# A change to a kernel

A Trainium2 kernel in raw Bass. Each change is traced through the code before it is run; then its result is given, and at the end why.

## The inputs

From the reference program:

~~~python
kernel_name = 'mk_lm_tower_d1_tok_ids1024_r4_5d1fcb'
~~~

The reference program's inputs, by name, type and shape:

~~~text
x: int32 [16, 128]
L0_tok_embedding: float32 [8000, 256]
L0_attn_ln_w: float32 [256]
L0_attn_ln_b: float32 [256]
L0_attn_W_in: float32 [1024, 256]
L0_attn_conv_w: float32 [512, 4]
L0_attn_conv_b: float32 [512]
L0_attn_W_xproj: float32 [48, 512]
L0_attn_W_dt: float32 [512, 16]
L0_attn_b_dt: float32 [512]
L0_attn_A_log: float32 [512, 16]
L0_attn_Dskip: float32 [512]
L0_attn_W_out: float32 [256, 512]
L0_ffn_router_w: float32 [8, 256]
L0_ffn_w1: float32 [8, 1024, 256]
L0_ffn_b1: float32 [8, 1024]
L0_ffn_w2: float32 [8, 256, 1024]
L0_ffn_b2: float32 [8, 256]
~~~

## The kernel

This version passes the check below. Parts that the changes do not touch are left out, as marked.

~~~python
from contextlib import ExitStack
import concourse.bass as bass
from concourse import mybir
ALU = mybir.AluOpType
ACT = mybir.ActivationFunctionType
F32 = mybir.dt.float32
F32R = mybir.dt.float32r
I32 = mybir.dt.int32
U32 = mybir.dt.uint32
AX_X = mybir.AxisListType.X
class Chain:
    def __init__(self, eng, sem):
        self.eng, self.sem, self.base, self.local = eng, sem, 0, 0
    def then(self, ins):
        ins.then_inc(self.sem, 1)
        self.local += 1
    def settle(self):
        self.eng.wait_ge(self.sem, self.base + self.local)
    def enter(self, turn, per_turn):
        self.start, self.per_turn = self.base + self.local, per_turn
        self.base, self.local = self.start + turn * per_turn, 0
    def leave(self, turns):
        assert self.local == self.per_turn, (self.local, self.per_turn)
        self.base, self.local = self.start + turns * self.per_turn, 0
def tower_kernel(nc, ids, emb_w, ln_w, ln_b, w_in, conv_w, conv_b, w_xp, w_dt, b_dt, a_log, d_skip,
                 w_out, w_router, w1, b1, w2, b2, out):
    P = 128
    VOCAB, C = emb_w.shape
    L, SEQS = ids.shape
    NTOK = SEQS * L
    DI = w_out.shape[0]
    NS = a_log.shape[1]
    R = w_dt.shape[0]
    PR = w_xp.shape[1]
    TAPS = conv_w.shape[1]
    E, _, H = w1.shape
    KC, ND, KH = C // P, DI // P, H // P
    GT = 4
    NG = SEQS // GT
    GW = GT * L
    TOPK = 2
    TILES = (TOPK * NTOK + E * (P - 1)) // P
    BANK = 512
    HB = H // BANK
    EPS = 1e-5
    A_LOG_MAX = 84.0
    CSL = 4
    ABK = 2
    LOADS = 13
    HALF = 64
    HIGH = -(1 << 12)
    assert L == P and PR == R + 2 * NS and TILES % 2 == 1 and ND == CSL == GT and GW == BANK
    c_dram = nc.dram_tensor("c_rows", [NG * NS, GW], F32).ap()
    x2_dram = nc.dram_tensor("expert_in", [NTOK, C], F32).ap()
    sum_dram = nc.dram_tensor("sums", [NTOK + P, C], F32).ap()
    ctx = ExitStack()
    with ctx:
        def sb(name, shape, dt=F32):
            return ctx.enter_context(nc.sbuf_tensor(name, shape, dt))
        def sem(name):
            return ctx.enter_context(nc.semaphore(name))
        ident = sb("ident", [P, P])
        before = sb("before", [P, P])
# ... lines 64 to 96 left out
        xt = sb("xt", [P, 2, C])
        xT = sb("xT", [P, KC * P])
        hact = sb("hact", [P, H])
        hT = sb("hT", [P, KH * P])
        yt = sb("yt", [P, 2, C])
# ... lines 102 to 105 left out
        WORDS = 160 * 256
        arena = sb("arena", [P, WORDS])
        at = [0]
        def carve(*shape):
            size = 1
            for n in shape:
                size *= n
            v = arena[:, at[0]:at[0] + size]
            at[0] += size
            assert at[0] <= WORDS, at
            if len(shape) == 2:
                v = v.rearrange("p (a b) -> p a b", b=shape[1])
            elif len(shape) == 3:
                v = v.rearrange("p (a b c) -> p a b c", b=shape[1], c=shape[2])
            return v
        xconv = carve(NG, ND, GW)
        zgate = carve(NG, ND, GW)
        dt_sb = carve(NG, ND, GW)
        wxp_sb = carve(ND, P)
        wdt_sb = carve(DI)
        wout_sb = carve(ND, C)
        lnw_sb = carve(KC)
        lnb_sb = carve(KC)
        convw_sb = carve(ND, TAPS)
        convb_sb = carve(ND)
        bdt_sb = carve(ND)
        a_sb = carve(ND, NS)
        dskip_sb = carve(ND)
        dtu = carve(ND, GW)
        x1tmp = carve(2, C)
        x2 = carve(GT, C)
        x1 = x2
        front_at = at[0]
        win_sb = carve(KC, 2 * DI)
        xnT = carve(KC, GW)
        conv_acc = carve(ND, GW)
        sp_e = carve(ND, GW)
        sp_t = dtu
        sp_r = carve(ND, GW)
        at[0] = front_at
        h_buf = carve(ND, GW)
        dbu = carve(ND, GW)
        g_buf = carve(ND, GW)
        c_bc = carve(CSL, GW)
        yg = carve(ND, GW)
        x2T = hact[:, :]
        proj_hi = yt[:, :, :].rearrange("p k c -> p (k c)")
        projT = xt[:, :, :].rearrange("p k c -> p (k c)")
        xn4 = hact[:, :].rearrange("p (j c) -> p j c", c=C)
        xnT = hT[:, :].rearrange("p (c t) -> p c t", t=GW)
        assert GT * KC * P == H
        at[0] = 0
        w1_sb = carve(E, KC, H)
        w2_sb = carve(E, KH, C)
        assert KC * H == KH * C == ND * GW and E == 2 * NG
        b1_bc = carve(E, H)
        b2_bc = h_res[:, 0:E, :]
# ... lines 163 to 187 left out
        slot_f = carve(TOPK, SEQS)
        slot_i = carve(TOPK, SEQS).bitcast(I32)
        slot_a = carve(TOPK, SEQS).bitcast(I32)
        slot_b = carve(TOPK, SEQS).bitcast(I32)
        a_f = carve(TOPK, SEQS)
        b_f = carve(TOPK, SEQS)
        unused = carve(TILES)
        picked = carve(TOPK, SEQS, E)
        psum = [ctx.enter_context(nc.psum_tensor(f"bank{b}", [P, BANK], F32)) for b in range(8)]
        y_ps, a_ps, b_ps, o_ps = psum[0:ND], psum[4:4 + ABK], psum[6], psum[7]
        rank_ps, count_ps, order_ps = psum[3], psum[4], psum[5]
        up_ps, turn_ps, xturn_ps, down_ps = psum[0:2], psum[2:4], psum[6], psum[7]
        names = """ids_in weights_in setup_done ids_clean rows_clear a_bounded a_exp a_neg
            var1_ready rstd1_ready var2_ready rstd2_ready xn_ready xnT_ready in_ready step_ready
            conv_started conv_done xconv_ready zgate_ready proj_ready c_stored step_read step_logged dt_ready dt2_ready split_ready c_kept
            pool_turns dve_turns dtu_ready decay_ready b_ready dbu_ready scan_ready g_ready g_used y_ready yg_ready mix_ready
            h2_ready var3_ready rstd3_ready x2_ready x2_stored h2_stored x2_turned x2T_ready logits_ready
            logits_read mixer_done shifted expo_ready hot_ready ranks_ready order_ready onehots_ready lists_ready warmed
            bias_in experts_ready from_ready xt_turned xT_ready up_ready biased hact_ready hid_turned
            hT0_ready hT1_ready down_ready yt_ready to_ready yt_added yt_free out_stored zero_stored
            dve_chain act_chain pool_chain""".split()
        s = {n: sem(n) for n in names}
        emb_in = [sem(f"emb_in{g}") for g in range(3)]
        c_in = [sem(f"c_in{k}") for k in range(CSL)]
        e_in = [sem(f"expert_in{e}") for e in range(E)]
        x_in = [sem(f"xt_in{k}") for k in range(2)]
        def bc(ap, axis, *shape):
            return ap.unsqueeze(axis).broadcast_to([P, *shape])
        def seqs(ap):
            return ap.rearrange("p (s t) -> p s t", t=L)
        TURN0, TURN1, TURN2 = 5, 8, 11
        xz_ps, turned_ps, proj_ps = psum[0:ND], psum[ND:ND + KC], psum[6]
        step_ps = [psum[7], psum[6], psum[4], psum[5]]
        X_AT, Z_AT, IN, STEP = KC, KC + ND, KC + 2 * ND, 1 + ND
        block = ctx.enter_context(nc.Block())
        @block.sync
        def _(sp):
            sp.dma_start(id_raw[:, :], ids).then_inc(s["ids_in"], 16)
            loads = [
                (lnw_sb, ln_w.rearrange("(k p) -> p k", p=P)), (lnb_sb, ln_b.rearrange("(k p) -> p k", p=P)),
                (win_sb, w_in.rearrange("(k p) e -> p k e", p=P)),
                (convw_sb, conv_w.rearrange("(k p) t -> p k t", p=P)),
# ... lines 230 to 239 left out
            for dst, src in loads:
                sp.dma_start(dst, src, allow_slow_non_contiguous=True).then_inc(s["weights_in"], 16)
            sp.wait_ge(s["setup_done"], 1)
            sp.dma_start(sum_dram[NTOK:NTOK + P, :], zero_row[:, :]).then_inc(s["zero_stored"], 16)
            sp.sem_inc(s["c_kept"], 1)
            with sp.Fori(0, NG) as g:
                sp.wait_ge(s["proj_ready"], g + 1)
                sp.dma_start(c_dram[bass.ts(g, NS), :], projT[R + NS:PR, :]).then_inc(s["c_stored"], 16)
                sp.wait_ge(s["c_stored"], g * 16 + 16)
                sp.sem_inc(s["c_kept"], 1)
            sp.wait_ge(s["c_stored"], 16 * NG)
            sp.wait_ge(s["dt_ready"], 1 + NG * ND // 2)
            sp.wait_ge(s["dt2_ready"], 1 + NG * ND // 2)
            def load_c(q, k):
                sp.dma_start(c_bc[:, k, :], c_dram[bass.ds(q, 1), :].broadcast_to([P, GW])).then_inc(c_in[k], 16)
            for k in range(CSL):
                load_c(k, k)
            def next_c(m, k):
                q = m * CSL + k
                sp.wait_ge(s["g_ready"], ND + ND * (q - CSL + 1))
                load_c(q, k)
            def load_w1(e):
                sp.dma_start(w1_sb[:, e, :, :], w1[e].rearrange("(k p) h -> p k h", p=P)).then_inc(e_in[e], 16)
            def load_w2(e):
                sp.dma_start(w2_sb[:, e, :, :], w2[e].rearrange("(k p) c -> p k c", p=P)).then_inc(e_in[e], 16)
            MG = NS // CSL
# ... lines 266 to 301 left out
        def _(pool):
            chain = Chain(pool, s["pool_chain"])
            pool.sem_inc(s["yt_free"], 2)
            pool.sem_inc(s["dt_ready"], 1)
# ... lines 306 to 318 left out
            nc.gpsimd.affine_select(out=before[:, :], in_=before[:, :], compare_op=ALU.is_gt, fill=0.0,
                                    base=0, pattern=[[1, P]], channel_multiplier=-1).then_inc(s["setup_done"], 1)
            pool.wait_ge(s["ids_clean"], 1)
            def gather(g):
                for i in range(g * GT, g * GT + GT):
                    nc.gpsimd.indirect_dma_start(
                        out=h_res[:, i, :], out_offset=None, in_=emb_w,
                        in_offset=bass.IndirectOffsetOnAxis(ap=id_u[:, i:i + 1], axis=0)).then_inc(emb_in[min(g, 2)], 16)
            def inputs(g):
                pool.wait_ge(s["var1_ready"], g + 1)
                nc.gpsimd.tensor_tensor(rstdf[:, :], varf[:, :], power[:, 0:GT], ALU.pow).then_inc(s["rstd1_ready"], 1)
                pool.wait_ge(s["var2_ready"], g + 1)
                nc.gpsimd.tensor_tensor(rstdg[:, :], varg[:, :], power[:, 0:GT], ALU.pow).then_inc(s["rstd2_ready"], 1)
            def past():
                pool.sem_inc(s["pool_turns"], 1)
            def steps(g):
                for d in range(ND // 2):
                    k = d
                    pool.wait_ge(s["step_logged"], g * ND + d + 1)
                    past()
                    chain.then(nc.gpsimd.tensor_scalar(sp_t[:, k, :], sp_e[:, d, :], 1.0, -1.0, ALU.add, ALU.add))
                    chain.settle()
                    past()
                    chain.then(nc.gpsimd.tensor_tensor(sp_t[:, k, :], sp_e[:, d, :], sp_t[:, k, :], ALU.subtract))
                    chain.settle()
                    past()
                    chain.then(nc.gpsimd.tensor_tensor(sp_t[:, k, :], sp_t[:, k, :], dt_sb[:, g, d, :], ALU.add))
                    chain.settle()
                    past()
                    nc.gpsimd.tensor_tensor(dt_sb[:, g, d, :], sp_t[:, k, :], sp_r[:, d, :],
                                            ALU.add).then_inc(s["dt_ready"], 1)
            gather(0)
            gather(1)
# ... lines 352 to 360 left out
            steps(NG - 2)
            steps(NG - 1)
            pool.sem_inc(s["g_ready"], ND)
            def products(m):
                for k in range(CSL):
                    for d in range(ND):
                        u = (m * CSL + k) * ND + d
                        if d == 0:
                            pool.wait_ge(c_in[k], 16 * m + 16)
                        pool.wait_ge(s["scan_ready"], ABK + u + 1)
                        pool.wait_ge(s["g_used"], u + 1)
                        nc.gpsimd.tensor_tensor(g_buf[:, d, :], h_buf[:, d, :], c_bc[:, k, :],
                                                ALU.mult).then_inc(s["g_ready"], 1)
            def root(g):
                pool.wait_ge(s["var3_ready"], g + 1)
                nc.gpsimd.tensor_tensor(rstdh[:, :], varh[:, :], power[:, 0:GT], ALU.pow).then_inc(s["rstd3_ready"], 1)
            MG = NS // CSL
            with pool.Fori(0, MG) as m:
                products(m)
# ... lines 380 to 384 left out
            root(NG - 1)
            def load_x(i, k, turned=True):
                pool.wait_ge(s["from_ready"], i + 1)
                if turned:
                    pool.wait_ge(s["xt_turned"], i - 1)
                past()
                nc.gpsimd.indirect_dma_start(
                    out=xt[:, k, :], out_offset=None, in_=x2_dram,
                    in_offset=bass.IndirectOffsetOnAxis(ap=from_u[k][:, :], axis=0)).then_inc(x_in[k], 16)
            def add_y(i, k, first=False):
                pool.wait_ge(s["to_ready"], i + 1)
                pool.wait_ge(s["yt_ready"], i + 2)
                if not first:
                    pool.wait_ge(s["yt_added"], 16 * i)
                    pool.sem_inc(s["yt_free"], 1)
                past()
                nc.gpsimd.indirect_dma_start(
                    out=sum_dram, out_offset=bass.IndirectOffsetOnAxis(ap=to_u[k][:, :], axis=0),
                    in_=yt[:, k, :], in_offset=None, compute_op=ALU.add).then_inc(s["yt_added"], 16)
            pool.wait_ge(s["x2_stored"], 16 * NG)
            load_x(0, 0, False)
            load_x(1, 1, False)
            load_x(2, 0)
            pool.wait_ge(s["h2_stored"], 16 * NG)
            pool.wait_ge(s["zero_stored"], 16)
            load_x(3, 1)
            add_y(0, 0, True)
# ... lines 412 to 420 left out
        def _(act):
# ... lines 422 to 427 left out
            def store_post(g):
                act.wait_ge(s["h2_ready"], g * GT + GT)
                act.dma_start(sum_dram[bass.ts(g, GW), :].rearrange("(j p) c -> p j c", p=P),
                              h_res[:, bass.ts(g, GT), :]).then_inc(s["h2_stored"], 16)
                act.wait_ge(s["x2_ready"], g * GT + GT)
                act.dma_start(x2_dram[bass.ts(g, GW), :].rearrange("(j p) c -> p j c", p=P),
                              x2).then_inc(s["x2_stored"], 16)
            def turned(g):
                for c in range(KC):
                    act.wait_ge(s["in_ready"], g * IN + c + 1)
                    nc.scalar.activation(xnT[:, c, :], turned_ps[c][:, :], ACT.Identity,
                                         bias=lnb_sb[:, c:c + 1], scale=lnw_sb[:, c:c + 1]).then_inc(s["xnT_ready"], 1)
            def conv_starts(g):
                for d in range(ND):
                    if not (isinstance(g, int) and g == 0):
                        act.wait_ge(s["xconv_ready"], 1 + (g - 1) * ND + d + 1)
                    act.wait_ge(s["in_ready"], g * IN + X_AT + d + 1)
                    nc.scalar.activation(conv_acc[:, d, :], xz_ps[d][:, :], ACT.Identity,
                                         bias=convb_sb[:, d:d + 1],
                                         scale=convw_sb[:, d, TAPS - 1:TAPS]).then_inc(s["conv_started"], 1)
            def conv_outs(g):
                for d in range(ND):
                    act.wait_ge(s["conv_done"], g * ND + d + 1)
                    nc.scalar.activation(xconv[:, g, d, :], conv_acc[:, d, :],
                                         ACT.Silu).then_inc(s["xconv_ready"], 1)
            def gates(g):
                for d in range(ND):
                    act.wait_ge(s["in_ready"], g * IN + Z_AT + d + 1)
                    nc.scalar.activation(zgate[:, g, d, :], xz_ps[d][:, :],
                                         ACT.Silu).then_inc(s["zgate_ready"], 1)
            def projected(g):
                act.wait_ge(s["step_ready"], g * STEP + 1)
                act.wait_ge(s["split_ready"], 1 + 2 * g)
                act.wait_ge(s["c_kept"], 1 + g)
                nc.scalar.activation(projT, proj_ps[:, :], ACT.Copy).then_inc(s["proj_ready"], 1)
            def step_inputs(g):
                act.wait_ge(s["dt_ready"], 1 + g * (ND // 2))
                act.wait_ge(s["dt2_ready"], 1 + g * (ND // 2))
                for d in range(ND):
                    act.wait_ge(s["step_ready"], g * STEP + d + 2)
                    chain.then(nc.scalar.activation(sp_e[:, d, :], step_ps[d][:, :], ACT.Abs,
                                                    bias=bdt_sb[:, d:d + 1]))
                    nc.scalar.activation(sp_r[:, d, :], step_ps[d][:, :], ACT.Relu,
                                         bias=bdt_sb[:, d:d + 1]).then_inc(s["step_read"], 1)
            def steps(g):
                chain.settle()
                chain.then(nc.scalar.activation(sp_e, sp_e, ACT.Exp, scale=-1.0))
                chain.settle()
                for d in range(ND):
                    nc.scalar.activation(dt_sb[:, g, d, :], sp_e[:, d, :], ACT.Ln,
                                         bias=1.0).then_inc(s["step_logged"], 1)
            turned(0)
            conv_starts(0)
            conv_outs(0)
            gates(0)
            with act.Fori(1, NG) as g:
                chain.enter(g - 1, ND + 1)
                turned(g)
                projected(g - 1)
                conv_starts(g)
                step_inputs(g - 1)
                conv_outs(g)
                gates(g)
                steps(g - 1)
                chain.leave(NG - 1)
            projected(NG - 1)
            step_inputs(NG - 1)
            steps(NG - 1)
            act.wait_ge(s["a_neg"], 1)
            nc.scalar.activation(warm[:, :], a_sb[:, 0, 0:1], ACT.Exp).then_inc(s["warmed"], 1)
            act.wait_ge(s["dt_ready"], 1 + NG * ND // 2)
            act.wait_ge(s["dt2_ready"], 1 + NG * ND // 2)
            def decays(g, n0, n1):
                with act.Fori(n0, n1) as n:
                    for d in range(ND):
                        u = (g * NS + n) * ND + d
                        act.wait_ge(s["scan_ready"], u + 1)
                        nc.scalar.activation(seqs(a_ps[d % ABK][:, :])[:, :, 1:L], seqs(dt_sb[:, g, d, :])[:, :, 1:L],
                                             ACT.Exp, scale=a_sb[:, d, bass.ds(n, 1)]).then_inc(s["decay_ready"], 1)
            def x2T_copy(g, half):
                act.wait_ge(s["x2_turned"], 2 * g + half + 1)
                nc.scalar.activation(x2T[:, bass.ts(half, BANK)], o_ps[:, :], ACT.Copy).then_inc(s["x2T_ready"], 1)
            decays(0, 0, NS)
            with act.Fori(1, NG) as g:
                decays(g, 0, TURN0 + 3)
                store_post(g - 1)
                x2T_copy(g - 1, 0)
                decays(g, TURN0 + 3, TURN1 + 3)
                x2T_copy(g - 1, 1)
                decays(g, TURN1 + 3, NS)
            store_post(NG - 1)
            x2T_copy(NG - 1, 0)
            x2T_copy(NG - 1, 1)
            act.wait_ge(s["shifted"], 1)
            nc.scalar.activation(ex, ex, ACT.Exp).then_inc(s["expo_ready"], 1)
            def xT_copy(i):
                act.wait_ge(s["xt_turned"], i + 1)
                nc.scalar.activation(xT[:, :], xturn_ps[:, 0:KC * P], ACT.Copy).then_inc(s["xT_ready"], 1)
            def gelu(i):
                for b in range(HB):
                    act.wait_ge(s["biased"], HB * i + b + 1)
                    nc.scalar.activation(hact[:, bass.ts(b, BANK)], up_ps[b][:, :],
                                         ACT.Gelu_apprx_tanh).then_inc(s["hact_ready"], 1)
            def hT_copy(i):
                act.wait_ge(s["hid_turned"], 2 * i + 1)
                nc.scalar.activation(hT[:, 0:BANK], turn_ps[0][:, :], ACT.Copy).then_inc(s["hT0_ready"], 1)
            xT_copy(0)
            gelu(0)
# ... lines 536 to 544 left out
        def _(dve):
# ... lines 546 to 561 left out
            dve.wait_ge(s["weights_in"], 16 * LOADS)
            nc.vector.tensor_scalar(a_sb, a_sb, A_LOG_MAX, None, ALU.min).then_inc(s["a_bounded"], 1)
            chain.settle()
            dve.wait_ge(s["a_exp"], 1)
            nc.vector.tensor_scalar(a_sb, a_sb, -1.0, None, ALU.mult).then_inc(s["a_neg"], 1)
            def first_norm(dst, i):
                return nc.vector.tensor_scalar(dst, h_res[:, bass.ds(i, 1), :], mean1[:, bass.ds(i, 1)],
                                               rstd1[:, bass.ds(i, 1)], ALU.subtract, ALU.mult)
            def past():
                dve.sem_inc(s["dve_turns"], 1)
            def variances(g, mv, var, ready):
                past()
                for j in range(GT):
                    chain.then(nc.vector.bn_aggr(mv[:, j, :], st[:, j, :]))
                chain.settle()
                nc.vector.tensor_scalar(var[:, :], mv[:, :, 1], EPS, None, ALU.add).then_inc(s[ready], 1)
            def first_norms(g):
                if not (isinstance(g, int) and g == 0):
                    dve.wait_ge(s["xn_ready"], g * GT)
                for j in range(GT):
                    i = g * GT + j
                    chain.then(nc.vector.tensor_scalar(h_res[:, bass.ds(i, 1), :], h_res[:, bass.ds(i, 1), :],
                                                       id_ok[:, bass.ds(i, 1)], None, ALU.mult))
                chain.settle()
                past()
                for j in range(GT):
                    chain.then(nc.vector.bn_stats(st[:, j, :], h_res[:, bass.ds(g * GT + j, 1), :]))
                chain.settle()
                variances(g, mvf, varf, "var1_ready")
                dve.wait_ge(s["rstd1_ready"], g + 1)
                for j in range(GT):
                    chain.then(nc.vector.tensor_scalar(x1[:, j, :], h_res[:, bass.ds(g * GT + j, 1), :], mvf[:, j, 0:1],
                                                       rstdf[:, j:j + 1], ALU.subtract, ALU.mult))
                chain.then(nc.vector.tensor_scalar(mean1[:, bass.ts(g, GT)], mvf[:, :, 0], 1.0, None, ALU.mult))
                chain.then(nc.vector.tensor_scalar(rstd1[:, bass.ts(g, GT)], rstdf[:, :], 1.0, None, ALU.mult))
                chain.settle()
                past()
                for j in range(GT):
                    chain.then(nc.vector.bn_stats(st[:, j, :], x1[:, j, :]))
                chain.settle()
                variances(g, mvg, varg, "var2_ready")
            def second_norms(g):
                if not (isinstance(g, int) and g == 0):
                    dve.wait_ge(s["in_ready"], (g - 1) * IN + KC)
                dve.wait_ge(s["rstd2_ready"], g + 1)
                for j in range(GT):
                    nc.vector.tensor_scalar(xn4[:, j, :], x1[:, j, :], mvg[:, j, 0:1], rstdg[:, j:j + 1],
                                            ALU.subtract, ALU.mult).then_inc(s["xn_ready"], 1)
            def convs(g):
                for back in range(1, TAPS):
                    for d in range(ND):
                        if back == 1:
                            dve.wait_ge(s["conv_started"], g * ND + d + 1)
                        x_ps, acc = seqs(xz_ps[d][:, :]), seqs(conv_acc[:, d, :])
                        ins = nc.vector.scalar_tensor_tensor(
                            out=acc[:, :, back:L], in0=x_ps[:, :, 0:L - back],
                            scalar=convw_sb[:, d, TAPS - 1 - back:TAPS - back], in1=acc[:, :, back:L],
                            op0=ALU.mult, op1=ALU.add)
                        if back < TAPS - 1:
                            chain.then(ins)
                        else:
                            ins.then_inc(s["conv_done"], 1)
                    if back < TAPS - 1:
                        chain.settle()
            def split(g):
                dve.wait_ge(s["proj_ready"], g + 1)
                dve.wait_ge(s["split_ready"], 1 + 2 * g)
                past()
                chain.then(nc.vector.tensor_scalar(proj_hi.bitcast(I32), projT.bitcast(I32), HIGH, None,
                                                   ALU.bitwise_and))
                chain.settle()
                past()
                nc.vector.tensor_scalar(proj_hl[0:HALF, g, :], proj_hi[0:HALF, :], 1.0, None,
                                        ALU.mult).then_inc(s["split_ready"], 1)
                nc.vector.tensor_tensor(proj_hl[HALF:P, g, :], projT[HALF:P, :], proj_hi[HALF:P, :],
                                        ALU.subtract).then_inc(s["split_ready"], 1)
            def steps(g):
                for d in range(ND // 2, ND):
                    dve.wait_ge(s["step_logged"], g * ND + d + 1)
                    chain.then(nc.vector.tensor_scalar(sp_t[:, d, :], sp_e[:, d, :], 1.0, -1.0, ALU.add, ALU.add))
                chain.settle()
                for d in range(ND // 2, ND):
                    chain.then(nc.vector.tensor_tensor(sp_t[:, d, :], sp_e[:, d, :], sp_t[:, d, :], ALU.subtract))
                chain.settle()
                for d in range(ND // 2, ND):
                    chain.then(nc.vector.tensor_tensor(sp_t[:, d, :], sp_t[:, d, :], dt_sb[:, g, d, :], ALU.add))
                chain.settle()
                for d in range(ND // 2, ND):
                    nc.vector.tensor_tensor(dt_sb[:, g, d, :], sp_t[:, d, :], sp_r[:, d, :],
                                            ALU.add).then_inc(s["dt2_ready"], 1)
            dve.wait_ge(emb_in[0], 16 * GT)
            first_norms(0)
            second_norms(0)
            dve.wait_ge(emb_in[1], 16 * GT)
            first_norms(1)
            dve.wait_ge(emb_in[2], 16 * GT * (NG - 2))
            second_norms(1)
            convs(0)
            with dve.Fori(1, NG - 1) as g:
                chain.enter(g - 1, 6 * GT + 2 + (TAPS - 2) * ND + 1 + 3 * ND // 2)
                first_norms(g + 1)
                second_norms(g + 1)
                split(g - 1)
                convs(g)
                steps(g - 1)
                chain.leave(NG - 2)
            split(NG - 2)
            convs(NG - 1)
            steps(NG - 2)
            split(NG - 1)
            steps(NG - 1)
            dve.wait_ge(s["dt_ready"], 1 + NG * ND // 2)
            dve.wait_ge(s["dt2_ready"], 1 + NG * ND // 2)
            for k in range(ABK):
                nc.vector.memset(seqs(a_ps[k][:, :])[:, :, 0:1], 0.0).then_inc(s["scan_ready"], 1)
            def inputs(g):
                for d in range(ND):
                    nc.vector.tensor_tensor(dtu[:, d, :], dt_sb[:, g, d, :], xconv[:, g, d, :],
                                            ALU.mult).then_inc(s["dtu_ready"], 1)
            def step(g, n):
                q = g * NS + n
                def input_of(d):
                    if d == 0:
                        dve.wait_ge(s["dtu_ready"], g * ND + ND)
                        dve.wait_ge(s["b_ready"], q + 1)
                    nc.vector.tensor_tensor(dbu[:, d, :], dtu[:, d, :], b_ps[:, :], ALU.mult
                                            ).then_inc(s["dbu_ready"], 1)
                def scan_of(d):
                    u = q * ND + d
                    dve.wait_ge(s["decay_ready"], u + 1)
                    dve.wait_ge(s["dbu_ready"], 1 + u + 1)
                    dve.wait_ge(s["g_ready"], u + 1)
                    nc.vector.tensor_tensor_scan(h_buf[:, d, :], a_ps[d % ABK][:, :], dbu[:, d, :], 0.0,
                                                 ALU.mult, ALU.add).then_inc(s["scan_ready"], 1)
                input_of(0)
                for d in range(1, ND):
                    input_of(d)
                    scan_of(d - 1)
                scan_of(ND - 1)
            def gated(g):
                for d in range(ND):
                    dve.wait_ge(s["y_ready"], g * ND + d + 1)
                    chain.then(nc.vector.scalar_tensor_tensor(
                        out=yg[:, d, :], in0=xconv[:, g, d, :], scalar=dskip_sb[:, d:d + 1], in1=y_ps[d][:, :],
                        op0=ALU.mult, op1=ALU.add))
                chain.settle()
                for d in range(ND):
                    nc.vector.tensor_tensor(yg[:, d, :], yg[:, d, :], zgate[:, g, d, :],
                                            ALU.mult).then_inc(s["yg_ready"], 1)
            def mixed(g, half):
                for j in (2 * half, 2 * half + 1):
                    i = g * GT + j
# ... lines 714 to 717 left out
                chain.settle()
                dve.wait_ge(s["mix_ready"], 2 * g + half + 1)
                for j in (2 * half, 2 * half + 1):
                    i = g * GT + j
                    nc.vector.tensor_tensor(h_res[:, bass.ds(i, 1), :], h_res[:, bass.ds(i, 1), :],
                                            o_ps[:, bass.ts(j % 2, C)].unsqueeze(1), ALU.add
                                            ).then_inc(s["h2_ready"], 1)
                dve.wait_ge(s["h2_ready"], g * GT + 2 * half + 2)
                past()
                for j in (2 * half, 2 * half + 1):
                    chain.then(nc.vector.bn_stats(st[:, j, :], h_res[:, bass.ds(g * GT + j, 1), :]))
                chain.settle()
            def third_norm(g):
                if not (isinstance(g, int) and g == 0):
                    dve.wait_ge(s["x2_stored"], g * 16)
                    dve.wait_ge(s["x2_turned"], g * 2)
                dve.wait_ge(s["rstd3_ready"], g + 1)
                for j in range(GT):
                    nc.vector.tensor_scalar(x2[:, j, :], h_res[:, bass.ds(g * GT + j, 1), :], mvh[:, j, 0:1],
                                            rstdh[:, j:j + 1], ALU.subtract, ALU.mult).then_inc(s["x2_ready"], 1)
            def logits_copy(g):
                dve.wait_ge(s["logits_ready"], g + 1)
                nc.vector.tensor_scalar(lg[:, bass.ts(g, GT), :], o_ps[:, 0:GT * E].rearrange("p (i e) -> p i e", e=E),
                                        1.0, None, ALU.mult).then_inc(s["logits_read"], 1)
            inputs(0)
            with dve.Fori(0, NS) as n:
# ... lines 744 to 876 left out
            def from_index(i, k):
                nc.vector.tensor_scalar(from_u[k][:, :], from_t[:, bass.ds(i, 1)], 1.0, None,
                                        ALU.mult).then_inc(s["from_ready"], 1)
            def bias_up(i):
                e = dve.value_load(tile_e[0:1, bass.ds(i, 1)], min_val=0, max_val=E - 1)
                for b in range(HB):
                    dve.wait_ge(s["up_ready"], HB * i + b + 1)
                    nc.vector.tensor_tensor(up_ps[b][:, :], up_ps[b][:, :],
                                            b1_bc[:, bass.ds(e, 1), bass.ts(b, BANK)], ALU.add
                                            ).then_inc(s["biased"], 1)
            def hT_copy(i):
                dve.wait_ge(s["hid_turned"], 2 * i + 2)
                nc.vector.tensor_copy(hT[:, BANK:2 * BANK], turn_ps[1][:, :]).then_inc(s["hT1_ready"], 1)
# ... lines 890 to 921 left out
        def _(pe):
            def mm(dst, lhsT, rhs, first=True, last=True):
                return nc.tensor.matmul(dst, lhsT, rhs, start=first, stop=last)
            pe.wait_ge(s["setup_done"], 3)
            pe.wait_ge(s["rows_clear"], 3)
            pe.wait_ge(s["weights_in"], 16 * LOADS)
            def turn_rows(g):
                if not (isinstance(g, int) and g == 0):
                    pe.wait_ge(s["step_read"], 1 + (g - 1) * ND)
                pe.wait_ge(s["xn_ready"], g * GT + GT)
                for c in range(KC):
                    for j in range(GT):
                        ins = nc.tensor.transpose(turned_ps[c][:, bass.ts(j, P)], xn4[:, j, bass.ts(c, P)], ident[:, :])
                    ins.then_inc(s["in_ready"], 1)
            def inputs(g, gate):
                for d in range(ND):
                    if gate:
                        pe.wait_ge(s["conv_done"], g * ND + d + 1)
                    elif not (isinstance(g, int) and g == 0):
                        pe.wait_ge(s["zgate_ready"], (g - 1) * ND + d + 1)
                    if d == 0 and not gate:
                        pe.wait_ge(s["xnT_ready"], g * KC + KC)
                    for c in range(KC):
                        ins = mm(xz_ps[d][:, :], win_sb[:, c, bass.ts(ND * gate + d, P)], xnT[:, c, :],
                                 c == 0, c == KC - 1)
                    ins.then_inc(s["in_ready"], 1)
            def project(g):
                pe.wait_ge(s["xconv_ready"], 1 + g * ND + ND)
                pe.wait_ge(s["step_read"], 1 + g * ND)
                for d in range(ND):
                    ins = mm(proj_ps[:, :], wxp_sb[:, d, :], xconv[:, g, d, :], d == 0, d == ND - 1)
                ins.then_inc(s["step_ready"], 1)
            def steps(g):
                pe.wait_ge(s["proj_ready"], g + 1)
                for d in range(ND):
                    mm(step_ps[d][:, :], wdt_sb[0:R, bass.ts(d, P)], projT[0:R, :]
                       ).then_inc(s["step_ready"], 1)
            turn_rows(0)
            inputs(0, False)
            inputs(0, True)
            with pe.Fori(1, NG) as g:
                turn_rows(g)
                project(g - 1)
                inputs(g, False)
                steps(g - 1)
                inputs(g, True)
            project(NG - 1)
            steps(NG - 1)
            pe.sem_inc(s["g_used"], ND)
            pe.wait_ge(s["dt_ready"], 1 + NG * ND // 2)
            pe.wait_ge(s["dt2_ready"], 1 + NG * ND // 2)
            pe.wait_ge(s["split_ready"], 1 + 2 * NG)
            def b_row(g, n):
                pe.wait_ge(s["dbu_ready"], 1 + (g * NS + n) * ND)
                mm(b_ps[:, :], pick_b[:, n:n + 1].broadcast_to([P, P]),
                   proj_hl[:, g, :]).then_inc(s["b_ready"], 1)
            def y_add(g, n):
                for d in range(ND):
                    if n == 0 and d == 0:
                        pe.wait_ge(s["yg_ready"], 1 + g * ND)
                    pe.wait_ge(s["g_ready"], ND + (g * NS + n) * ND + d + 1)
                    mm(y_ps[d][:, :], ident[:, :], g_buf[:, d, :], n == 0, n == NS - 1).then_inc(s["g_used"], 1)
            def y_tell(g):
                for d in range(ND):
                    pe.wait_ge(s["g_used"], ND + (g * NS + NS - 1) * ND + d + 1)
                    pe.sem_inc(s["y_ready"], 1)
            def mix(g, half):
                if half == 0:
                    pe.wait_ge(s["yg_ready"], 1 + g * ND + ND)
                    pe.wait_ge(s["logits_read"], 1 + g)
                else:
                    pe.wait_ge(s["h2_ready"], g * GT + 2)
                for j in (2 * half, 2 * half + 1):
                    for d in range(ND):
                        ins = mm(o_ps[:, bass.ts(j % 2, C)], yg[:, d, bass.ts(j, P)], wout_sb[:, d, :],
                                 d == 0, d == ND - 1)
                ins.then_inc(s["mix_ready"], 1)
            def turn(g, half):
                if half == 0:
                    pe.wait_ge(s["x2_ready"], g * GT + GT)
                else:
                    pe.wait_ge(s["x2T_ready"], 2 * g + 1)
                for j in (2 * half, 2 * half + 1):
                    for c in range(KC):
                        ins = nc.tensor.transpose(o_ps[:, bass.ts((j % 2) * KC + c, P)], x2[:, j, bass.ts(c, P)],
                                                  ident[:, :])
                ins.then_inc(s["x2_turned"], 1)
            def logits(g):
                pe.wait_ge(s["x2T_ready"], 2 * g + 2)
                for j in range(GT):
                    for c in range(KC):
                        ins = mm(o_ps[:, bass.ts(j, E)], x2T[:, bass.ts(j * KC + c, P)], router_sb[:, c, :],
                                 c == 0, c == KC - 1)
                ins.then_inc(s["logits_ready"], 1)
            def scan_group(g, post, last=False):
                for n in range(NS):
                    if n + 1 < NS:
                        b_row(g, n + 1)
                    elif not last:
                        b_row(g + 1, 0)
                    y_add(g, n)
                    if post and n == 0:
                        mix(g - 1, 0)
                    if post and n == 1:
                        mix(g - 1, 1)
                    if post and n == TURN0:
                        turn(g - 1, 0)
                    if post and n == TURN1:
                        turn(g - 1, 1)
                    if post and n == TURN2:
                        logits(g - 1)
                y_tell(g)
# ... lines 1034 to 1046 left out
            for r in range(TOPK * SEQS):
                pe.wait_ge(s["onehots_ready"], TOPK + r + 1)
                ins = mm(order_ps[:, 0:3 * TILES], hot_b[:, r, :], to_add[:, r, :, :].rearrange("p a t -> p (a t)"),
                         r == 0, r == TOPK * SEQS - 1)
            ins.then_inc(s["order_ready"], 1)
            pe.wait_ge(s["lists_ready"], 1)
            def turn_x(i, k, m):
                pe.wait_ge(x_in[k], 16 * m + 16)
                pe.wait_ge(s["xT_ready"], 1 + i)
                for c in range(KC):
                    ins = nc.tensor.transpose(xturn_ps[:, bass.ts(c, P)], xt[:, k, bass.ts(c, P)], ident[:, :])
                ins.then_inc(s["xt_turned"], 1)
            def up(i):
                e = pe.value_load(tile_e[0:1, bass.ds(i, 1)], min_val=0, max_val=E - 1)
                pe.wait_ge(s["experts_ready"], e + 1)
                pe.wait_ge(s["xT_ready"], 1 + i + 1)
                for b in range(HB):
                    for c in range(KC):
                        ins = mm(up_ps[b][:, :], xT[:, bass.ts(c, P)],
                                 w1_sb[:, bass.ds(e, 1), c, bass.ts(b, BANK)], c == 0, c == KC - 1)
                    ins.then_inc(s["up_ready"], 1)
            def turn_h(i):
                for b in range(2):
                    pe.wait_ge(s["hact_ready"], HB * i + b + 1)
                    pe.wait_ge(s[("hT0_ready", "hT1_ready")[b]], 1 + i)
                    for j in range(4):
                        ins = nc.tensor.transpose(turn_ps[b][:, bass.ts(j, P)], hact[:, bass.ts(4 * b + j, P)],
                                                  ident[:, :])
                    ins.then_inc(s["hid_turned"], 1)
            def down(i):
                e = pe.value_load(tile_e[0:1, bass.ds(i, 1)], min_val=0, max_val=E - 1)
                pe.wait_ge(s["yt_ready"], 1 + i)
                pe.wait_ge(s["hT0_ready"], 1 + i + 1)
                pe.wait_ge(s["hT1_ready"], 1 + i + 1)
                for h in range(KH):
                    ins = mm(down_ps[:, 0:C], hT[:, bass.ts(h, P)], w2_sb[:, bass.ds(e, 1), h, :],
                             h == 0, h == KH - 1)
                ins.then_inc(s["down_ready"], 1)
# ... lines 1085 to 1101 left out
def kernel(x, L0_tok_embedding, L0_attn_ln_w, L0_attn_ln_b, L0_attn_W_in, L0_attn_conv_w, L0_attn_conv_b,
# ... lines 1103 to 1117 left out
    for name, a in given.items():
        a = _np.ascontiguousarray(a)
        arrays[f"in_{name}"] = a
        args.append(nc.dram_tensor(f"in_{name}", a.shape, _mybir.dt.from_np(a.dtype), kind="ExternalInput").ap())
    seqs, length = x.shape
    shape = (seqs, length, L0_tok_embedding.shape[1])
    args.append(nc.dram_tensor("out", shape, _mybir.dt.float32, kind="ExternalOutput").ap())
# ... lines 1125 to 1128 left out
~~~

## The check

Each version is built for the chip and then run in the instruction-level simulator with its race detector on. The run must end, and the outputs must be finite and agree with the reference within bounds. A version can fail by a data race, a semaphore race, a deadlock, NaN or inf, wrong values, a read of memory that it has not written, or a refusal by the build. The simulator fills memory that was never written with NaN and refuses most reads of bytes that still belong to an earlier tile.

## Change 1, to the kernel above

~~~diff
--- before.py
+++ after.py
@@ -45,7 +45,9 @@
     EPS = 1e-5
     A_LOG_MAX = 84.0
     CSL = 4
-    ABK = 2
+    ASL = 2
+    NR = 2
+    NT = ND - NR
     LOADS = 13
     HALF = 64
     HIGH = -(1 << 12)
@@ -131,6 +133,7 @@
         bdt_sb = carve(ND)
         a_sb = carve(ND, NS)
         dskip_sb = carve(ND)
+        bT = carve(GT, NG * NS)
         dtu = carve(ND, GW)
         x1tmp = carve(2, C)
         x2 = carve(GT, C)
@@ -144,12 +147,16 @@
         sp_r = carve(ND, GW)
         at[0] = front_at
         h_buf = carve(ND, GW)
-        dbu = carve(ND, GW)
+        dbu = carve(NR, GW)
+        decay = carve(ASL, GW)
         g_buf = carve(ND, GW)
         c_bc = carve(CSL, GW)
         yg = carve(ND, GW)
         x2T = hact[:, :]
         proj_hi = yt[:, :, :].rearrange("p k c -> p (k c)")
+        dtuT = hT[:, :].rearrange("p (j c) -> p j c", j=GT)
+        wT = [v[:, :, :] for v in (xt, yt)]
+        assert NT * P == C and GT == 4
         projT = xt[:, :, :].rearrange("p k c -> p (k c)")
         xn4 = hact[:, :].rearrange("p (j c) -> p j c", c=C)
         xnT = hT[:, :].rearrange("p (c t) -> p c t", t=GW)
@@ -194,12 +201,13 @@
         unused = carve(TILES)
         picked = carve(TOPK, SEQS, E)
         psum = [ctx.enter_context(nc.psum_tensor(f"bank{b}", [P, BANK], F32)) for b in range(8)]
-        y_ps, a_ps, b_ps, o_ps = psum[0:ND], psum[4:4 + ABK], psum[6], psum[7]
+        y_ps, dbt_ps, b_ps, o_ps = psum[0:ND], psum[4:4 + NT], psum[6], psum[7]
         rank_ps, count_ps, order_ps = psum[3], psum[4], psum[5]
         up_ps, turn_ps, xturn_ps, down_ps = psum[0:2], psum[2:4], psum[6], psum[7]
         names = """ids_in weights_in setup_done ids_clean rows_clear a_bounded a_exp a_neg
             var1_ready rstd1_ready var2_ready rstd2_ready xn_ready xnT_ready in_ready step_ready
-            conv_started conv_done xconv_ready zgate_ready proj_ready c_stored step_read step_logged dt_ready dt2_ready split_ready c_kept
+            conv_started conv_done xconv_ready zgate_ready proj_ready c_stored step_read step_logged dt_ready dt2_ready split_ready c_kept b_turned bT_ready
+            dtu_turned dtuT_ready wT_ready wT_used dbt_ready
             pool_turns dve_turns dtu_ready decay_ready b_ready dbu_ready scan_ready g_ready g_used y_ready yg_ready mix_ready
             h2_ready var3_ready rstd3_ready x2_ready x2_stored h2_stored x2_turned x2T_ready logits_ready
             logits_read mixer_done shifted expo_ready hot_ready ranks_ready order_ready onehots_ready lists_ready warmed
@@ -217,7 +225,8 @@
             return ap.rearrange("p (s t) -> p s t", t=L)
         TURN0, TURN1, TURN2 = 5, 8, 11
         xz_ps, turned_ps, proj_ps = psum[0:ND], psum[ND:ND + KC], psum[6]
-        step_ps = [psum[7], psum[6], psum[4], psum[5]]
+        step_ps = [psum[7], psum[4], psum[5], psum[6]]
+        bturn_ps = psum[6]
         X_AT, Z_AT, IN, STEP = KC, KC + ND, KC + 2 * ND, 1 + ND
         block = ctx.enter_context(nc.Block())
         @block.sync
@@ -367,7 +376,7 @@
                         u = (m * CSL + k) * ND + d
                         if d == 0:
                             pool.wait_ge(c_in[k], 16 * m + 16)
-                        pool.wait_ge(s["scan_ready"], ABK + u + 1)
+                        pool.wait_ge(s["scan_ready"], ASL + u + 1)
                         pool.wait_ge(s["g_used"], u + 1)
                         nc.gpsimd.tensor_tensor(g_buf[:, d, :], h_buf[:, d, :], c_bc[:, k, :],
                                                 ALU.mult).then_inc(s["g_ready"], 1)
@@ -487,8 +496,8 @@
                 conv_starts(g)
                 step_inputs(g - 1)
                 conv_outs(g)
+                steps(g - 1)
                 gates(g)
-                steps(g - 1)
                 chain.leave(NG - 1)
             projected(NG - 1)
             step_inputs(NG - 1)
@@ -497,18 +506,38 @@
             nc.scalar.activation(warm[:, :], a_sb[:, 0, 0:1], ACT.Exp).then_inc(s["warmed"], 1)
             act.wait_ge(s["dt_ready"], 1 + NG * ND // 2)
             act.wait_ge(s["dt2_ready"], 1 + NG * ND // 2)
+            def inputs_turned(g):
+                for b in range(NT):
+                    act.wait_ge(s["dtu_turned"], g * NT + b + 1)
+                    nc.scalar.activation(dtuT[:, :, bass.ts(b, P)],
+                                         dbt_ps[b][:, :].rearrange("p (j c) -> p j c", j=GT),
+                                         ACT.Copy).then_inc(s["dtuT_ready"], 1)
+            def with_b(q, half):
+                if half == 0:
+                    act.wait_ge(s["wT_used"], 1 + q)
+                for j in range(2):
+                    nc.scalar.activation(wT[half][:, j, :], dtuT[:, 2 * half + j, :], ACT.Copy,
+                                         scale=bT[:, 2 * half + j, bass.ds(q, 1)]).then_inc(s["wT_ready"], 1)
             def decays(g, n0, n1):
                 with act.Fori(n0, n1) as n:
+                    q = g * NS + n
                     for d in range(ND):
-                        u = (g * NS + n) * ND + d
-                        act.wait_ge(s["scan_ready"], u + 1)
-                        nc.scalar.activation(seqs(a_ps[d % ABK][:, :])[:, :, 1:L], seqs(dt_sb[:, g, d, :])[:, :, 1:L],
+                        if d < 2:
+                            with_b(q, d)
+                        act.wait_ge(s["scan_ready"], q * ND + d + 1)
+                        nc.scalar.activation(seqs(decay[:, d % ASL, :])[:, :, 1:L],
+                                             seqs(dt_sb[:, g, d, :])[:, :, 1:L],
                                              ACT.Exp, scale=a_sb[:, d, bass.ds(n, 1)]).then_inc(s["decay_ready"], 1)
             def x2T_copy(g, half):
                 act.wait_ge(s["x2_turned"], 2 * g + half + 1)
                 nc.scalar.activation(x2T[:, bass.ts(half, BANK)], o_ps[:, :], ACT.Copy).then_inc(s["x2T_ready"], 1)
+            inputs_turned(0)
+            act.wait_ge(s["dtuT_ready"], NT)
             decays(0, 0, NS)
             with act.Fori(1, NG) as g:
+                act.wait_ge(s["wT_used"], 1 + g * NS)
+                inputs_turned(g)
+                act.wait_ge(s["dtuT_ready"], g * NT + NT)
                 decays(g, 0, TURN0 + 3)
                 store_post(g - 1)
                 x2T_copy(g - 1, 0)
@@ -635,6 +664,11 @@
                                         ALU.mult).then_inc(s["split_ready"], 1)
                 nc.vector.tensor_tensor(proj_hl[HALF:P, g, :], projT[HALF:P, :], proj_hi[HALF:P, :],
                                         ALU.subtract).then_inc(s["split_ready"], 1)
+                dve.wait_ge(s["b_turned"], g + 1)
+                past()
+                nc.vector.tensor_scalar(bT[:, :, bass.ts(g, NS)],
+                                        bturn_ps[:, :].rearrange("p (j r) -> p j r", r=P)[:, :, R:R + NS],
+                                        1.0, None, ALU.mult).then_inc(s["bT_ready"], 1)
             def steps(g):
                 for d in range(ND // 2, ND):
                     dve.wait_ge(s["step_logged"], g * ND + d + 1)
@@ -659,10 +693,10 @@
             convs(0)
             with dve.Fori(1, NG - 1) as g:
                 chain.enter(g - 1, 6 * GT + 2 + (TAPS - 2) * ND + 1 + 3 * ND // 2)
+                split(g - 1)
+                convs(g)
                 first_norms(g + 1)
                 second_norms(g + 1)
-                split(g - 1)
-                convs(g)
                 steps(g - 1)
                 chain.leave(NG - 2)
             split(NG - 2)
@@ -672,10 +706,10 @@
             steps(NG - 1)
             dve.wait_ge(s["dt_ready"], 1 + NG * ND // 2)
             dve.wait_ge(s["dt2_ready"], 1 + NG * ND // 2)
-            for k in range(ABK):
-                nc.vector.memset(seqs(a_ps[k][:, :])[:, :, 0:1], 0.0).then_inc(s["scan_ready"], 1)
+            for k in range(ASL):
+                nc.vector.memset(seqs(decay[:, k, :])[:, :, 0:1], 0.0).then_inc(s["scan_ready"], 1)
             def inputs(g):
-                for d in range(ND):
+                for d in [*range(NR, ND), *range(NR)]:
                     nc.vector.tensor_tensor(dtu[:, d, :], dt_sb[:, g, d, :], xconv[:, g, d, :],
                                             ALU.mult).then_inc(s["dtu_ready"], 1)
             def step(g, n):
@@ -689,15 +723,18 @@
                 def scan_of(d):
                     u = q * ND + d
                     dve.wait_ge(s["decay_ready"], u + 1)
-                    dve.wait_ge(s["dbu_ready"], 1 + u + 1)
+                    if d < NR:
+                        dve.wait_ge(s["dbu_ready"], 1 + q * NR + d + 1)
+                    else:
+                        dve.wait_ge(s["dbt_ready"], q * NT + d - NR + 1)
                     dve.wait_ge(s["g_ready"], u + 1)
-                    nc.vector.tensor_tensor_scan(h_buf[:, d, :], a_ps[d % ABK][:, :], dbu[:, d, :], 0.0,
+                    source = dbu[:, d, :] if d < NR else dbt_ps[d - NR][:, :]
+                    nc.vector.tensor_tensor_scan(h_buf[:, d, :], decay[:, d % ASL, :], source, 0.0,
                                                  ALU.mult, ALU.add).then_inc(s["scan_ready"], 1)
-                input_of(0)
-                for d in range(1, ND):
+                for d in range(NR):
                     input_of(d)
-                    scan_of(d - 1)
-                scan_of(ND - 1)
+                for d in range(ND):
+                    scan_of(d)
             def gated(g):
                 for d in range(ND):
                     dve.wait_ge(s["y_ready"], g * ND + d + 1)
@@ -953,7 +990,12 @@
                 ins.then_inc(s["step_ready"], 1)
             def steps(g):
                 pe.wait_ge(s["proj_ready"], g + 1)
-                for d in range(ND):
+                for j in range(GT):
+                    ins = nc.tensor.transpose(bturn_ps[:, bass.ts(j, P)], projT[:, bass.ts(j, P)], ident[:, :])
+                ins.then_inc(s["b_turned"], 1)
+                for d in range(ND):
+                    if d == ND - 1:
+                        pe.wait_ge(s["bT_ready"], g + 1)
                     mm(step_ps[d][:, :], wdt_sb[0:R, bass.ts(d, P)], projT[0:R, :]
                        ).then_inc(s["step_ready"], 1)
             turn_rows(0)
@@ -967,16 +1009,37 @@
                 inputs(g, True)
             project(NG - 1)
             steps(NG - 1)
+            pe.sem_inc(s["wT_used"], 1)
             pe.sem_inc(s["g_used"], ND)
             pe.wait_ge(s["dt_ready"], 1 + NG * ND // 2)
             pe.wait_ge(s["dt2_ready"], 1 + NG * ND // 2)
             pe.wait_ge(s["split_ready"], 1 + 2 * NG)
             def b_row(g, n):
-                pe.wait_ge(s["dbu_ready"], 1 + (g * NS + n) * ND)
+                pe.wait_ge(s["dbu_ready"], 1 + (g * NS + n) * NR)
                 mm(b_ps[:, :], pick_b[:, n:n + 1].broadcast_to([P, P]),
                    proj_hl[:, g, :]).then_inc(s["b_ready"], 1)
-            def y_add(g, n):
-                for d in range(ND):
+            def turn_inputs(g):
+                pe.wait_ge(s["dtu_ready"], g * ND + NT)
+                pe.wait_ge(s["scan_ready"], ASL + g * NS * ND)
+                for b in range(NT):
+                    for j in range(GT):
+                        ins = nc.tensor.transpose(dbt_ps[b][:, bass.ts(j, P)], dtu[:, NR + b, bass.ts(j, P)],
+                                                  ident[:, :])
+                    ins.then_inc(s["dtu_turned"], 1)
+            def turn_back(q, b):
+                pe.wait_ge(s["wT_ready"], GT * q + GT)
+                pe.wait_ge(s["scan_ready"], ASL + (q - 1) * ND + NR + b + 1)
+                for j in range(GT):
+                    ins = nc.tensor.transpose(dbt_ps[b][:, bass.ts(j, P)], wT[j // 2][:, j % 2, bass.ts(b, P)],
+                                              ident[:, :])
+                ins.then_inc(s["dbt_ready"], 1)
+                if b == NT - 1:
+                    pe.wait_ge(s["dbt_ready"], q * NT + NT)
+                    pe.sem_inc(s["wT_used"], 1)
+            def y_add(g, n, turned=True):
+                for d in range(ND):
+                    if turned and d >= NR:
+                        turn_back(g * NS + n + 1, d - NR)
                     if n == 0 and d == 0:
                         pe.wait_ge(s["yg_ready"], 1 + g * ND)
                     pe.wait_ge(s["g_ready"], ND + (g * NS + n) * ND + d + 1)
@@ -1014,12 +1077,15 @@
                                  c == 0, c == KC - 1)
                 ins.then_inc(s["logits_ready"], 1)
             def scan_group(g, post, last=False):
+                turn_inputs(g)
+                for b in range(NT):
+                    turn_back(g * NS, b)
                 for n in range(NS):
                     if n + 1 < NS:
                         b_row(g, n + 1)
                     elif not last:
                         b_row(g + 1, 0)
-                    y_add(g, n)
+                    y_add(g, n, n + 1 < NS)
                     if post and n == 0:
                         mix(g - 1, 0)
                     if post and n == 1:
~~~

### Trace

1. Hunks in order.
 - Constants: `ABK` goes; `ASL=2`, `NR=2`, `NT=2` come.
 - `bT = carve(GT, NG*NS)` is placed ahead of `dtu`.
 - `dbu` shrinks to `NR` slots and `decay` (`ASL`) is added in the arena.
 - New aliases: `dtuT` over `hT`, and `wT` over `xt` and `yt`.
 - Banks 4 and 5 become `dbt_ps`, with new semaphores. `step_ps` becomes banks 7, 4, 5, 6, and `bturn_ps` is bank 6.
 - Pool: one threshold in `products`.
 - ACT: `steps(g-1)` before `gates(g)`; `inputs_turned` and `with_b` are new; decays go to SBUF.
 - DVE: `split` copies B into `bT`; loop order changes; `inputs` order, scan sources and waits change.
 - PE: B transposes in `steps`, `turn_inputs`, `turn_back`, and `b_row` counts by `NR`.

2. Shapes. `NT * P == C` gives C=256, KC=2; H=1024, ND=4, GW=512. Space: `w1_sb`, `w2_sb` and `b1_bc` with E=8 take 16384+16384+8192 = 40960 words, exactly `WORDS`, so NG=4. Taking NS=16 and TAPS=4, the persistent part is 24576+2048+96+256+2048+512+1024 = 30560 words. The front adds 9216, giving 39776. The scan adds 2048+1024+1024+2048+2048+2048 = 10240, giving 40800 words = 163200 bytes against 163840. It fits.

3. Does the DVE reorder deadlock? At g=1, `split(0)` needs `proj_ready` 1 and `b_turned` 1. PE reaches `steps(0)` after `turn_rows(1)` (second_norms(1) ran before the loop), `project(0)` and `inputs(1, False)`. The last needs `zgate_ready` from gates(0) and `xnT_ready` from turned(1). PE then transposes B and stops at d=3 for `bT_ready` 1, which `split(0)` supplies. `convs(1)` needs conv_starts(1), which ACT issues before `step_inputs(0)`. `second_norms(2)` needs `in_ready` IN+KC, already given by turn_rows(1). At g=2 the same chain holds with norms one group ahead. After the loop, `split(2)`, `convs(3)`, `steps(2)`, `split(3)` follow the supply order. The chain total is unchanged, since the `bT` copy increments `bT_ready`. No cycle.

4. Banks in the front. Bank 6 holds proj, then B, then step d=3. B is written after `proj_ready` and step 3 after `bT_ready`; `project(g)` waits `step_read` 1+g*ND. Banks 4 and 5 take steps d=1, 2 after `xnT_ready` was met in `inputs(g, False)`; `turn_rows` waits for `step_read`. These hand-offs are ordered.

5. Scan values. `turn_back(0,b)` waits `wT_ready` 4 and `scan_ready` 2-4+2+b+1 = 1+b, satisfied by the memsets. For q=1, b=0 the threshold is 2+0+2+1 = 5: two memsets plus scans d=0,1,2, so bank 4 is released by its reader. b=1 gives 6. For g=1, `turn_inputs` waits 2+64, every scan of group 0. ACT `with_b(q,0)` waits `wT_used` 1+q: the initial one plus q completed pairs. `with_b(1,1)` follows decay (1,0), which waits `scan_ready` 5, scan (0,2); PE needs all of `wT_ready` 8 before transposing q=1. Scan (0,3) needs only data and `g_ready`, so it advances. The last q=63 passes `turned=False` after it, so no `turn_back(64)` is issued.

6. Decay and inputs. `decay_ready` u+1 guards reads; `scan_ready` q*4+d+1 guards slot d%2: at u=2 it needs 3, memsets plus scan 0. `input_of` gives NR increments per q and `b_row` waits 1+q*NR, consistent. `dtu` slots 2 and 3 come first, so `g*ND + NT` names them. Products wait `ASL + u + 1`, the same number as before. The scan takes one PSUM input; the Trainium skill's PSUM page limits VectorE to one, so it is legal. In `products` GpSimd touches only `h_buf`, `c_bc`, `g_buf`, all SBUF.

7. Who else uses the new aliases? `dtuT` lies on `hT`, the old `xnT`: last read by PE inputs(3), before project(3), and ACT's write waits `dtu_turned` from later PE work. `wT[1]` lies on `yt`, the old `proj_hi`: read by DVE split(3), and PE waits `split_ready` 1+2*NG before `turn_inputs(0)`, which leads to ACT. `bT`: PE waited `bT_ready` 4 in steps(3), on the same chain. These close.

8. `wT[0]` lies on `xt`, which is `projT`. Readers of the last `projT` (g=3) are PE steps(3), DVE split(3), and a DMA on the sync queue: `sp.dma_start(c_dram[bass.ts(g, NS), :], projT[R + NS:PR, :]).then_inc(s["c_stored"], 16)`. Does ACT's first `nc.scalar.activation(wT[half][:, j, :], ...)` wait for that DMA? Its completion is visible as `c_stored` 64, then `c_kept` 5 through `sp.sem_inc`. ACT's waits on `c_kept` are `1 + g` in `projected`; the last, g=3, asks 4, which is group 2's store. After that ACT waits on `dt_ready` 7, `dt2_ready` 7, `step_ready`, its own `act_chain`, `a_neg`, `dt_ready` 9, `dt2_ready` 9, `dtu_turned` 1 and 2, `dtuT_ready` 2 and `wT_used` 1.

9. Could an indirect path carry it? `dtu_turned` comes from PE, which waited `dt_ready`, `dt2_ready`, `split_ready` 9, `dtu_ready` 2 and `scan_ready` 2. Those come from Pool `steps`, DVE `steps`, `split(3)`, `inputs(0)` and the memsets, none of which waits on `c_stored`, `c_kept` or `c_in`. `wT_used` 1 is a plain PE increment after steps(3). The first consumer of sync's later work is Pool `products` at `c_in[0]`, and ACT's first `with_b(0,0)` precedes even decay (0,0), without which no product exists. So nothing orders the DMA's read of `xt` partitions R+NS..PR before ACT writes all 128 partitions of `xt`. In the former code the next writer of `xt` was `load_x`, far behind the c loads.

10. Does queue position help? The DMA is started from `proj_ready` 4 by sync, and DMA completion is known only through the full semaphore count, as the Trainium skill's DMA page says. Time usually separates the two, so the stored C rows may be right, but the edge is missing. The existing `c_kept` wait protects this very buffer for groups 0 to 2.

11. Left out partly: the DVE scan loop, the sync weight loads and PE lines before `scan_group`. The memsets and first `inputs(0)` are printed, and the first `with_b` needs only those plus `turn_inputs(0)`, so an unseen PE wait is the only place that could add the edge.

12. Weighing: counts, banks and space close. The one fault is the unordered pair of the group 3 C store reading `xt` and ACT's first `wT[0]` write, present on every run and met at the start of the scan. A race report is the forecast.

Verdict before the run: it fails with a data race (chance of passing: 20 in 100).

### Result

The version failed with a data race.

~~~text
RaceCondition: Single-core race (core 0)
WRITE(xt) without proper synchronization with prior op READ(xt) that updates c_stored to 64, but this WRITE only waited on c_stored >= 48. The prior op is SDMA packets on HWDGE queue of SP (qSPDynamicHW) engines 0,1,2,3,4,5,6,7,8,9,10,11,12,13,14,15 (#18 on engine 0).
Prior Instruction I-83 :  SP DMACopy out=[dt.float32@c_rows_set:R[SP_tmp_81][[512, 16], [1, 512]], R64[SP_bcreg1_lo:SP_bcreg1_hi]] in=[dt.float32@xt_set+16384:[[512, 16], [1, 512]], R64[SP_bcreg1_lo:SP_bcreg1_hi]] queue=qSPDynamicHW mode=Copy oob_is_err=True cce_op=AluOpType.bypass single_packet=False ant_dge_precooked=True  update:S[c_stored]+=16
Current Instruction I-1214 : ACT Activation out=[dt.float32@xt_set:[[512, 128], [1, 256]]] in=[dt.float32@hT_set:[[1024, 128], [1, 256]], 0, dt.float32@arena_set:R[Activation_tmp_1212][[40960, 128], [1, 1]], 0] func=ActivationFunctionType.Copy  update:S[wT_ready]++1
~~~

## Trying a fix

Step 8 found this fault. I-83 is the group 3 C store, reading `xt` and bringing `c_stored` to 64; I-1214 is the `with_b(0, 0)` write through `wT[0]`. The message's 48 is group 2's store, reached through `c_kept` 4. ACT needs `c_kept` 5 before that write.

~~~diff
--- before.py
+++ after.py
@@ -532,4 +532,5 @@
                 act.wait_ge(s["x2_turned"], 2 * g + half + 1)
                 nc.scalar.activation(x2T[:, bass.ts(half, BANK)], o_ps[:, :], ACT.Copy).then_inc(s["x2T_ready"], 1)
+            act.wait_ge(s["c_kept"], 1 + NG)
             inputs_turned(0)
             act.wait_ge(s["dtuT_ready"], NT)
~~~

Sync raises `c_kept` to 1 + NG = 5 only after `c_stored` 64, so every C store has finished reading `xt` before `wT[0]` is written. That path needs only `proj_ready` 4, which ACT has already given, so no cycle arises and no count or space changes. The printed `yt` and `hT` hand-offs recount as ordered. The remaining risk is a second fault hidden by this early stop, likely in aliases or loops that left-out lines also use. Chance of passing: 77 in 100.

The patched version passed the check.

The run confirms that the added wait closes the race in the simulator; the patched version was not run on a chip. The patch cures the fault and keeps the change. It gives up the overlap of `inputs_turned(0)`, which writes `hT`, with the last store. The forecast's "needs only `proj_ready` 4" is too narrow: sync also waits for `setup_done` and for each store's `c_stored` count. Its "likely in aliases or loops" was a guess at left-out lines.

## Why change 1 failed

The rule comes from the message: an engine's write must be ordered, directly or through other engines, after the completion of an earlier DMA that reads the same bytes, here shown by `c_stored` 64. The Trainium skill's DMA page agrees that only the full increment shows completion.

Before the change the next printed writer of `xt` was `load_x`. It runs after products that waited on `c_in`, whose loads sync issues after `c_stored` 64.

On a chip the edge is missing too, and a late store would save overwritten C rows. Much work lies between, so actual damage is unclear (not run).

The trace in hindsight. The forecast was right, by the real cause. Steps 8 and 9 decided it, and both hold. Recounted: arena 40800 of 40960 words, `turn_back` thresholds 1, 2, 5 and 6, `scan_ready` 66 for group 1, `dt_ready` 9, `c_kept` 5 at the end. Step 11 names the left-out DVE, sync and PE lines; the result settles that no unseen wait supplied the edge. Its claim that an unseen PE wait was "the only place" is too narrow: the left-out Pool lines before `steps(NG - 2)` could also have held a wait, since ACT waits for `dt_ready` 9. Step 2 took NS=16, which the message's 16 rows confirm. The patched version's pass supports steps 2 to 7 on space, deadlock and banks in the simulator.

To carry over. When a change reuses a buffer under a new name, list every last reader, DMA stores included. Then check that the new writer is ordered, by its own wait or through a chain of waits, after the final trip's completion count, since a per-trip wait inside the old loop may cover only the trip before.
